# A change to a kernel

A Trainium2 kernel in Tile. Each change is traced through the code before it is run; then its result is given, and at the end why.

## The inputs

From the reference program:

~~~python
kernel_name = 'mk_gnn_resnorm_d2_gnn_r8_10e588'
~~~

The reference program's inputs, by name, type and shape:

~~~text
x: float32 [2500, 256]
src: int32 [82500]
dst: int32 [82500]
edge_type_8: int32 [82500]
edge_weight1: float32 [82500, 1]
L0_gnn_basis: float32 [2, 8, 256, 256]
L0_gnn_coeff: float32 [2, 8, 8]
L0_gnn_bias: float32 [2, 256]
L1_gnn_W_in: float32 [256, 256]
L1_gnn_b_in: float32 [256]
L1_gnn_W_agg: float32 [3, 256, 256]
L1_gnn_W_self: float32 [3, 256, 256]
L1_gnn_b_hid: float32 [3, 256]
L1_gnn_W_out: float32 [256, 256]
L1_gnn_b_out: float32 [256]
~~~

## The kernel

This version passes the check below.

~~~python
import math
from contextlib import ExitStack
import numpy as np
import concourse.bass as bass
import concourse.tile as tile
from concourse import mybir
from concourse._compat import with_exitstack
F32 = mybir.dt.float32
F16 = mybir.dt.float16
I32 = mybir.dt.int32
AF = mybir.ActivationFunctionType
OP = mybir.AluOpType
AX = mybir.AxisListType
PSUM = bass.MemoryType.PSUM
DRAM = bass.MemoryType.DRAM
P = 128
N = 2500
E = 82500
D = 256
R = 8
B = 8
EPS = 1e-5
NCH = -(-E // P)
LAST = E - (NCH - 1) * P
NT = -(-N // P)
TRI = [(0, 7), (2, 12), (5, 16)]
QUI = [(0, 7), (2, 12), (5, 16), (9, 20), (12, 25)]
TW, QW = 16, 25
NTRI, NQUI = NCH // 3, NCH // 5
assert NTRI * 3 == NCH and NQUI * 5 == NCH
GT = 8
NG = -(-NTRI // GT)
NPAD = N + 28
DB = 512
NDB = -(-N // DB)
SC = 32.0
SW = 256.0
MARGIN = 4.8
GA = 15
SA = 8
GAP = 24
LAGA = 26
PARTS = [(0, 6), (6, 12), (12, 16)]
BATCH = [(264, 17), (456, 13), (592, 5)]
def rows_of(t):
    return min(P, N - t * P)
def group_tiles():
    mean = E / N
    def dev(e):
        t = e / E
        return MARGIN * math.sqrt((E - N) * t * (1 - t)) + 40
    lo, hi = [], []
    for g in range(NG):
        e0, e1 = g * GT * 3 * P, min((g + 1) * GT * 3 * P, E) - 1
        lo.append(max(0, math.floor((e0 - dev(e0)) / mean) - 1) // P)
        hi.append((min(N, math.ceil((e1 + dev(e1)) / mean) + 2) - 1) // P)
    return lo, hi
TLO, THI = group_tiles()
NB = len(TRI) + len(QUI) + 1
def shape_constants():
    g = np.arange(NCH) // (GT * 3)
    crow = np.stack([np.array(TLO)[g] * P, np.array(THI)[g] * P])
    p = np.arange(P)
    ccol = np.concatenate([(p % TW)[:, None], (p[:, None] % 16 == np.arange(16)[None, :])], 1)
    cmax = np.array([b for _, b in TRI] + [b for _, b in QUI] + [P])
    cmin = np.array([a for a, _ in TRI] + [a for a, _ in QUI] + [0])
    return crow.astype(np.float32), ccol.astype(np.float32), np.concatenate([cmin, cmax]).astype(np.float32)
def bcast_rows(ap, n):
    return bass.AP(tensor=ap.tensor, offset=ap.offset, ap=[[0, P], [1, n]])
class Steps:
    def __init__(self):
        self.work = {}
        self.now = -1
    def at(self, step, fn, *args):
        assert step > self.now
        self.work.setdefault(step, []).append((fn, args))
    def run_until(self, step):
        while self.now < step:
            self.now += 1
            for fn, args in self.work.pop(self.now, ()):
                fn(*args)
def layernorm(nc, pool, y, n, eps):
    st = pool.tile([P, nc.vector.BN_STATS_DIM], F32, name="st")
    nc.vector.bn_stats(st[:n], y[:n])
    mv = pool.tile([P, nc.vector.BN_AGGR_DIM], F32, name="mv")
    nc.vector.bn_aggr(mv[:n], st[:n])
    sd = pool.tile([P, 1], F32, name="sd")
    nc.scalar.activation(sd[:n], mv[:n, 1:2], AF.Sqrt, bias=eps[:n])
    nc.vector.reciprocal(sd[:n], sd[:n])
    nc.vector.tensor_scalar(y[:n], y[:n], mv[:n, 0:1], sd[:n], op0=OP.subtract, op1=OP.mult)
def general(ctx, tc, x, srcT, dstT, etT, nrmT, basis, coeff, bias, w_in, b_in, w_agg, w_self, b_hid,
            w_out, b_out, out, x_d, h_d, x1_d):
    nc = tc.nc
    one = ctx.enter_context(tc.tile_pool(name="g_one", bufs=1))
    two = ctx.enter_context(tc.tile_pool(name="g_two", bufs=2))
    ps_s = ctx.enter_context(tc.tile_pool(name="g_ps_s", bufs=1, space=PSUM))
    ps_o = ctx.enter_context(tc.tile_pool(name="g_ps_o", bufs=1, space=PSUM))
    H = NT // 2
    iota = one.tile([P, H * P], F32, name="g_iota")
    nc.gpsimd.iota(iota, pattern=[[1, H * P]], base=0, channel_multiplier=0,
                   allow_small_or_imprecise_dtypes=True)
    iop = one.tile([P, 1], F32, name="g_iop")
    nc.gpsimd.iota(iop, pattern=[[0, 1]], base=0, channel_multiplier=1,
                   allow_small_or_imprecise_dtypes=True)
    ident = one.tile([P, P], F32, name="g_ident")
    nc.vector.tensor_scalar(ident, iota[:, :P], iop, None, op0=OP.is_equal)
    eps = one.tile([P, 1], F32, name="g_eps")
    nc.vector.memset(eps, EPS)
    zero = one.tile([P, 2 * D], F32, name="g_zero")
    nc.vector.memset(zero, 0.0)
    ones = one.tile([P, D], F32, name="g_ones")
    nc.vector.memset(ones, 1.0)
    src = one.tile([P, NCH], I32, name="g_src")
    nc.sync.dma_start(src, srcT)
    rel = one.tile([P, NCH], I32, name="g_rel")
    nc.sync.dma_start(rel, etT)
    dst_i = one.tile([P, NCH], I32, name="g_dsti")
    nc.sync.dma_start(dst_i, dstT)
    nrm = one.tile([P, NCH], F32, name="g_nrm")
    nc.sync.dma_start(nrm, nrmT)
    dst = one.tile([P, NCH], F32, name="g_dst")
    nc.vector.tensor_copy(dst, dst_i)
    srcf = one.tile([P, NCH], F32, name="g_srcf")
    nc.vector.tensor_copy(srcf, src)
    srcr = one.tile([P, NCH], I32, name="g_srcr")
    nc.vector.tensor_scalar(srcr, src, float(R), None, op0=OP.mult)
    nc.vector.tensor_add(rel, srcr, rel)
    W0 = one.tile([P, 2, 2, R, D], F32, name="g_W0")
    cb = one.tile([P, B, 2, R], F32, name="g_cb")
    for b in range(B):
        nc.sync.dma_start(cb[:, b], bcast_rows(coeff[16 * b], 2 * R).rearrange("p (l r) -> p l r", l=2))
    for l in range(2):
        for h in range(2):
            for b in range(B):
                bs = two.tile([P, D], F32, name="g_bs")
                nc.sync.dma_start(bs, basis[l, b, h * P:(h + 1) * P])
                for r in range(R):
                    if b == 0:
                        nc.vector.tensor_scalar(W0[:, l, h, r], bs, cb[:, b, l, r:r + 1], None, op0=OP.mult)
                    else:
                        nc.vector.scalar_tensor_tensor(W0[:, l, h, r], bs, cb[:, b, l, r:r + 1], W0[:, l, h, r],
                                                       op0=OP.mult, op1=OP.add)
    mats = [w_in] + [w[l] for l in range(3) for w in (w_agg, w_self)] + [w_out]
    W1 = one.tile([P, len(mats), 2, D], F32, name="g_W1")
    for k, m in enumerate(mats):
        nc.sync.dma_start(W1[:, k], m.rearrange("(h p) o -> p h o", p=P))
    rows = [bias[0], bias[1], b_in, b_hid[0], b_hid[1], b_hid[2], b_out]
    bb = one.tile([P, len(rows), D], F32, name="g_bb")
    for k, m in enumerate(rows):
        nc.sync.dma_start(bb[:, k], bcast_rows(m, D))
    deg = one.tile([P, NT], F32, name="g_deg")
    def transposed(y, n):
        pt = ps_o.tile([P, 2, P], F32, name="g_pt")
        for f in range(2):
            nc.tensor.transpose(pt[:, f, :n], y[:n, f * P:(f + 1) * P], ident[:n, :n])
        yT = two.tile([P, 2, P], F32, name="g_yT")
        nc.vector.tensor_copy(yT[:, :, :n], pt[:, :, :n])
        return yT
    def segment_sum(table, ix, seg, weights, finish):
        for half in range(2):
            acc = ps_s.tile([P, H // 2, 2 * D], F32, name="g_acc")
            for k in range(H // 2):
                nc.tensor.matmul(acc[:, k], zero[:, :P], zero, start=True, stop=False, skip_group_check=True)
            def chunk(c, n):
                m = two.tile([P, 3], F32, name="g_m")
                nc.vector.tensor_scalar(m[:n, 0:1], seg[:n, c], -float(half * H * P), None, op0=OP.add)
                if weights:
                    nc.vector.tensor_copy(m[:n, 1:2], nrm[:n, c])
                else:
                    nc.vector.memset(m[:n, 1:2], 1.0)
                v = ones
                if table is not None:
                    o = two.tile([P, 1], I32, name="g_o")
                    nc.vector.tensor_copy(o[:n], ix[:n, c])
                    v = two.tile([P, D], F32, name="g_v")
                    nc.gpsimd.indirect_dma_start(
                        out=v[:n], out_offset=None, in_=table,
                        in_offset=bass.IndirectOffsetOnAxis(ap=o[:n, 0:1], axis=0))
                S = two.tile([P, H, P], F32, name="g_S")
                nc.vector.tensor_scalar(S[:n].rearrange("p a b -> p (a b)"), iota[:n], m[:n, 0:1], m[:n, 1:2],
                                        op0=OP.is_equal, op1=OP.mult)
                for k in range(H):
                    nc.tensor.matmul(acc[:, k // 2, (k % 2) * D:(k % 2 + 1) * D], S[:n, k], v[:n],
                                     start=False, stop=False, skip_group_check=True)
            with tc.For_i(0, NCH - 1, 1) as i:
                chunk(bass.ds(i, 1), P)
            chunk(slice(NCH - 1, NCH), LAST)
            for k in range(H):
                finish(half * H + k, acc[:, k // 2, (k % 2) * D:(k % 2 + 1) * D])
    def project(h):
        for t in range(NT):
            n = rows_of(t)
            y = two.tile([P, D], F32, name="g_y")
            nc.sync.dma_start(y[:n], h[t * P:t * P + n])
            yT = transposed(y, n)
            xr = two.tile([P, R, D], F32, name="g_xr")
            for r in range(0, R, 2):
                po = ps_o.tile([P, 2, D], F32, name="g_po")
                for q in range(2):
                    for f in range(2):
                        nc.tensor.matmul(po[:n, q], yT[:, f, :n], W0[:, layer, f, r + q], start=(f == 0), stop=(f == 1))
                nc.scalar.copy(xr[:n, r:r + 2], po[:n])
            nc.sync.dma_start(x_d[t * P:t * P + n], xr[:n])
    def product(ins, n, b):
        po = ps_o.tile([P, D], F32, name="g_pm")
        for k, (yT, m) in enumerate(ins):
            for f in range(2):
                nc.tensor.matmul(po[:n], yT[:, f, :n], W1[:, m, f], start=(k + f == 0),
                                 stop=(k == len(ins) - 1 and f == 1))
        z = two.tile([P, D], F32, name="g_z")
        nc.vector.tensor_add(z[:n], po[:n], bb[:n, b])
        return z
    def end_rel(t, acc):
        n = rows_of(t)
        y = two.tile([P, D], F32, name="g_y")
        nc.vector.tensor_add(y[:n], acc[:n], bb[:n, layer])
        if layer == 0:
            nc.scalar.activation(y[:n], y[:n], AF.Relu)
            nc.sync.dma_start(h_d[0][t * P:t * P + n], y[:n])
            return
        xt = two.tile([P, D], F32, name="g_xt")
        nc.sync.dma_start(xt[:n], x[t * P:t * P + n])
        nc.vector.tensor_add(y[:n], y[:n], xt[:n])
        layernorm(nc, two, y, n, eps)
        nc.sync.dma_start(x1_d[t * P:t * P + n], y[:n])
        z = product([(transposed(y, n), 0)], n, 2)
        nc.sync.dma_start(h_d[1][t * P:t * P + n], z[:n])
    for layer in range(2):
        project(h_d[0] if layer else x)
        segment_sum(x_d.rearrange("n r o -> (n r) o"), rel, dst, True, end_rel)
    def end_degree(t, acc):
        nc.vector.tensor_scalar(deg[:, t:t + 1], acc[:, 0:1], 1.0, None, op0=OP.max)
    segment_sum(None, None, srcf, False, end_degree)
    nc.vector.reciprocal(deg, deg)
    def end_mean(t, acc):
        n = rows_of(t)
        y = two.tile([P, D], F32, name="g_y")
        nc.vector.tensor_scalar(y[:n], acc[:n], deg[:n, t:t + 1], None, op0=OP.mult)
        aT = transposed(y, n)
        xt = two.tile([P, D], F32, name="g_xt")
        nc.sync.dma_start(xt[:n], h_d[(layer + 1) % 2][t * P:t * P + n])
        hT = transposed(xt, n)
        z = product([(aT, 1 + 2 * layer), (hT, 2 + 2 * layer)], n, 3 + layer)
        nc.scalar.activation(z[:n], z[:n], AF.Relu)
        if layer < 2:
            nc.sync.dma_start(h_d[layer % 2][t * P:t * P + n], z[:n])
            return
        q = product([(transposed(z, n), 7)], n, 6)
        xt = two.tile([P, D], F32, name="g_xt")
        nc.sync.dma_start(xt[:n], x1_d[t * P:t * P + n])
        nc.vector.tensor_add(q[:n], q[:n], xt[:n])
        layernorm(nc, two, q, n, eps)
        nc.sync.dma_start(out[t * P:t * P + n], q[:n])
    for layer in range(3):
        segment_sum(h_d[(layer + 1) % 2], dst_i, srcf, False, end_mean)
@with_exitstack
def gnn_kernel(ctx, tc, x, srcT, dstT, etT, nrmT, dst3, dst5, dst5q, dstk, crow, ccol, cbnd,
               basis, coeff, bias, w_in, b_in, w_agg, w_self, b_hid, w_out, b_out, out):
    nc = tc.nc
    ctx.enter_context(tc.manual_schedule())
    dram = ctx.enter_context(tc.tile_pool(name="dram", bufs=1, space=DRAM))
    wr_d = dram.tile([2, 2, R, D, D], F16, name="wr_d")
    h1_d = dram.tile([N, D], F32, name="h1_d")
    x1_d = dram.tile([N, D], F32, name="x1_d")
    h2_d = dram.tile([N, D], F32, name="h2_d")
    xr_d = dram.tile([N, R, D], F32, name="xr_d")
    part_d = dram.tile([NDB, 2, P, DB], F32, name="part_d")
    ideg_d = dram.tile([1, N], F32, name="ideg_d")
    fl = ctx.enter_context(tc.tile_pool(name="fl", bufs=1, side="right"))
    NF = 2 * NT + 2 * NB + 1
    ok = fl.tile([P, NF], F32, name="ok")
    bad = fl.tile([P, 1], I32, name="bad")
    with ExitStack() as fast:
        fast_path(fast, tc, x, srcT, dstT, etT, nrmT, dst3, dst5, dst5q, dstk, crow, ccol, cbnd,
                  basis, coeff, bias, w_in, b_in, w_agg, w_self, b_hid, w_out, b_out, out,
                  wr_d, h1_d, x1_d, part_d, ideg_d, ok)
    with tc.tile_pool(name="end", bufs=1) as end, tc.tile_pool(name="ps_end", bufs=1, space=PSUM) as ps_end:
        one = end.tile([P, P], F32, name="one")
        nc.vector.memset(one, 1.0)
        s = end.tile([P, 1], F32, name="s")
        nc.vector.reduce_sum(s, ok, axis=AX.X)
        ps = ps_end.tile([P, 1], F32, name="ps")
        nc.tensor.matmul(ps, one, s, start=True, stop=True)
        nc.vector.tensor_scalar(bad, ps, float(2 * N + P * 2 * NB + NDB), None, op0=OP.not_equal)
    v = nc.values_load(bad[0:1, 0:1], min_val=0, max_val=1)
    with tc.If(v > 0):
        with ExitStack() as gctx:
            general(gctx, tc, x, srcT, dstT, etT, nrmT, basis, coeff, bias, w_in, b_in, w_agg, w_self, b_hid,
                    w_out, b_out, out, xr_d, [h1_d, h2_d], x1_d)
def fast_path(ctx, tc, x, srcT, dstT, etT, nrmT, dst3, dst5, dst5q, dstk, crow, ccol, cbnd,
              basis, coeff, bias, w_in, b_in, w_agg, w_self, b_hid, w_out, b_out, out,
              wr_d, h1_d, x1_d, part_d, ideg_d, ok):
    nc = tc.nc
    keep = ctx.enter_context(tc.tile_pool(name="keep", bufs=1, side="right"))
    AT = keep.tile([P, NT, NPAD], F16, name="AT")
    ATz = AT.rearrange("p a b -> p (a b)").bitcast(F32)
    const = ctx.enter_context(tc.tile_pool(name="const", bufs=1))
    l0 = ctx.enter_context(ExitStack())
    edge = l0.enter_context(tc.tile_pool(name="edge", bufs=1))
    idx = edge.tile([P, NCH], I32, name="idx")
    HEAD = 48
    nc.sync.dma_start(idx[:, :HEAD], srcT[:, :HEAD])
    ident = const.tile([P, P], F32, name="ident")
    iota = const.tile([P, P], F32, name="iota")
    nc.gpsimd.iota(iota, pattern=[[1, P]], base=0, channel_multiplier=0,
                   allow_small_or_imprecise_dtypes=True)
    iop = const.tile([P, 1], F32, name="iop")
    nc.gpsimd.iota(iop, pattern=[[0, 1]], base=0, channel_multiplier=1,
                   allow_small_or_imprecise_dtypes=True)
    ccs = const.tile([P, 17], F32, name="ccs")
    eps = const.tile([P, 1], F32, name="eps")
    ones = const.tile([P, P], F16, name="ones")
    id16 = const.tile([P, P], F16, name="id16")
    one_r = const.tile([1, P], F32, name="one_r")
    gpool = l0.enter_context(tc.tile_pool(name="gpool", bufs=GA + 2))
    spool = l0.enter_context(tc.tile_pool(name="spool", bufs=SA + 4))
    apool = l0.enter_context(tc.tile_pool(name="apool", bufs=2))
    rpool = l0.enter_context(tc.tile_pool(name="rpool", bufs=2))
    ps_a = l0.enter_context(tc.tile_pool(name="ps_a", bufs=2, space=PSUM))
    ps_t = l0.enter_context(tc.tile_pool(name="ps_t", bufs=1, space=PSUM))
    ps_acc = l0.enter_context(tc.tile_pool(name="ps_acc", bufs=3, space=PSUM))
    nrm = edge.tile([P, NCH], F32, name="nrm")
    key = edge.tile([P, NCH], F32, name="key")
    bk = edge.tile([P, NG], F32, name="bk")
    bias_r = edge.tile([1, 2, D], F32, name="bias_r")
    W = edge.tile([P, 2, 2, R, D], F16, name="W")
    l01 = ExitStack()
    build = l01.enter_context(tc.tile_pool(name="build", bufs=1))
    bwork = l01.enter_context(tc.tile_pool(name="bwork", bufs=8))
    ps_b = l01.enter_context(tc.tile_pool(name="ps_b", bufs=2, space=PSUM))
    iota16 = build.tile([P, NT * 13], F16, name="iota16")
    nc.gpsimd.iota(iota16, pattern=[[1, NT * 13]], base=0, channel_multiplier=0,
                   allow_small_or_imprecise_dtypes=True)
    sl = build.tile([P, NCH], F32, name="sl")
    keyA = build.tile([P, NCH], F32, name="keyA")
    bq = build.tile([1, NQUI], I32, name="bq")
    bmx = build.tile([P, NB], F32, name="bmx")
    bmn = build.tile([P, NB], F32, name="bmn")
    gathered = {}
    def gather(layer, c, table):
        n = P if c < NCH - 1 else LAST
        g = gpool.tile([P, D], F32, name="g")
        nc.gpsimd.indirect_dma_start(
            out=g[:n], out_offset=None, in_=table,
            in_offset=bass.IndirectOffsetOnAxis(ap=idx[:n, c:c + 1], axis=0))
        gathered[layer, c] = g
    for c in range(GA):
        gather(0, c, x)
    steps = Steps()
    prep_ctx = ExitStack()
    prep = prep_ctx.enter_context(tc.tile_pool(name="prep", bufs=1))
    ti = prep.tile([P, NCH], I32, name="ti")
    tj = prep.tile([P, NCH], I32, name="tj")
    tb = prep.tile([P, NCH], I32, name="tb")
    rel3 = prep.tile([P, NCH], F32, name="rel3")
    def keys(c0, c1):
        s = slice(c0, c1)
        nc.sync.dma_start(ti[:, s], dstT[:, s])
        nc.sync.dma_start(tb[:, s], bcast_rows(dst3[c0:c1], c1 - c0))
        nc.sync.dma_start(tj[:, s], etT[:, s])
        nc.sync.dma_start(nrm[:, s], nrmT[:, s])
        if c0:
            nc.sync.dma_start(idx[:, s], srcT[:, s])
    def keys_1(c0, c1):
        s = slice(c0, c1)
        nc.vector.tensor_sub(rel3[:, s], ti[:, s], tb[:, s])
        for j, (a, b) in enumerate(TRI):
            s = slice(c0 + j, c1, 3)
            nc.vector.tensor_scalar(key[:, s], tj[:, s], float(b - a), float(a), op0=OP.mult, op1=OP.subtract)
        s = slice(c0, c1)
        nc.vector.tensor_add(key[:, s], key[:, s], rel3[:, s])
    keys(0, HEAD)
    nc.sync.dma_start(ccs, ccol)
    nc.vector.tensor_scalar(ident, iota, iop, None, op0=OP.is_equal)
    nc.vector.tensor_copy(id16, ident)
    keys_1(0, HEAD)
    nc.vector.memset(eps, EPS)
    nc.vector.memset(ones, 1.0)
    nc.vector.memset(one_r, 1.0)
    nc.vector.memset(ok, 0.0)
    cf = prep.tile([P, 2, R], F32, name="cf")
    nc.scalar.dma_start(cf.rearrange("p l r -> p (l r)"), coeff)
    mix = prep.tile([P, 2, R, 16], F32, name="mix")
    nc.vector.tensor_mul(mix, cf[:, :, :, None].to_broadcast([P, 2, R, 16]),
                         ccs[:, None, None, 1:17].to_broadcast([P, 2, R, 16]))
    def w_load(l, q):
        bs = prep.tile([P, 2, D], F32, name="bs", bufs=4)
        nc.sync.dma_start(bs, basis[l].rearrange("b (i k) o -> (b i) k o", k=16)[:, 2 * q:2 * q + 2])
        return bs
    def w_mix(l, q, bs, pool, name):
        wo = prep.tile([P, 2, 2, D], F16, name="wo", bufs=2)
        pw = pool.tile([P, 2, D], F32, name=name)
        nc.tensor.matmul(pw, mix[:, l].rearrange("p r i -> p (r i)"), bs, start=True, stop=True)
        nc.scalar.mul(wo[:, 0], pw, SW)
        nc.vector.scalar_tensor_tensor(wo[:, 1], pw, SW, wo[:, 0], op0=OP.mult, op1=OP.subtract)
        nc.scalar.dma_start(wr_d[l].rearrange("t r (i k) o -> (r i) t k o", k=16)[:, :, 2 * q:2 * q + 2], wo)
    def load_w(l):
        for t in range(2):
            for h in range(2):
                nc.sync.dma_start(W[:, t, h], wr_d[l, t, :, h * P:(h + 1) * P].rearrange("r p o -> p r o"))
    bss = [w_load(0, q) for q in range(4)]
    keys(HEAD, NCH)
    def w_first(q):
        w_mix(0, q, bss[q], ps_b, "pb")
        if q < 4:
            bss.append(w_load(0, q + 4))
        if q == 7:
            load_w(0)
    for q in range(8):
        steps.at(3 + 2 * q, w_first, q)
    tk = prep.tile([P, NG], I32, name="tk")
    def keys_2():
        keys_1(HEAD, NCH)
    def keys_3():
        nc.sync.dma_start(tk, dstk)
        nc.sync.dma_start(tb, bcast_rows(dst5, NCH))
        nc.sync.dma_start(bq, dst5q)
        nc.sync.dma_start(bias_r, bias[None])
    def keys_4():
        nc.vector.tensor_scalar(tj, idx, 127, None, op0=OP.bitwise_and)
        nc.vector.tensor_copy(sl, tj)
        nc.vector.tensor_scalar(tj, idx, 7, None, op0=OP.logical_shift_right)
        nc.vector.tensor_sub(rel3, ti, tb)
        for j, (a, b) in enumerate(QUI):
            s = slice(j, NCH, 5)
            nc.vector.tensor_scalar(keyA[:, s], tj[:, s], float(b - a), float(a), op0=OP.mult, op1=OP.subtract)
        nc.vector.tensor_add(keyA, keyA, rel3)
        nc.vector.tensor_copy(bk, tk)
        nc.vector.tensor_scalar(bk, bk, ccs[:, 0:1], None, op0=OP.add)
    def check_row(row):
        nc.sync.dma_start(tb if row is dst3 else tb.bitcast(F32), bcast_rows(row, NCH))
    def check(k, m, k_max=None, k_min=None):
        for j in range(m):
            v = rel3[:, j:NCH:m]
            if k_max is not False:
                nc.vector.tensor_reduce(bmx[:, k + j:k + j + 1], v, axis=AX.X, op=OP.max)
            if k_min is not False:
                nc.vector.tensor_reduce(bmn[:, k + j:k + j + 1], v, axis=AX.X, op=OP.min)
    def checks(k):
        if k == 0:
            check(3, 5)
            check_row(dst3)
        elif k == 1:
            nc.vector.tensor_sub(rel3, ti, tb)
            check(0, 3)
            check_row(crow[0])
        elif k == 2:
            nc.vector.tensor_sub(rel3, ti, tb.bitcast(F32))
            check(8, 1, k_max=False)
            check_row(crow[1])
        elif k == 3:
            nc.vector.tensor_sub(rel3, ti, tb.bitcast(F32))
            check(8, 1, k_min=False)
            bnd = prep.tile([P, 2 * NB], F32, name="bnd")
            nc.sync.dma_start(bnd, bcast_rows(cbnd, 2 * NB))
            nc.vector.tensor_tensor(ok[:, 2 * NT:2 * NT + NB], bmn, bnd[:, :NB], op=OP.is_ge)
            nc.vector.tensor_tensor(ok[:, 2 * NT + NB:2 * NT + 2 * NB], bmx, bnd[:, NB:], op=OP.is_lt)
    NZ = NT * NPAD // 2
    ZA = 16
    def zero(k):
        n = NZ // ZA
        (nc.vector.memset(ATz[:, k * n:(k + 1) * n], 0.0) if k % 3 == 2 else
         nc.scalar.memzero(ATz[:, k * n:(k + 1) * n]))
    for k in range(ZA):
        steps.at(1 + 2 * k, zero, k)
    steps.at(4, keys_2)
    steps.at(8, keys_3)
    steps.at(20, keys_4)
    w2 = []
    for q in range(8):
        t = 24 * (q + 7) + 13
        steps.at(t - 6, lambda q=q: w2.append(w_load(1, q)))
        steps.at(t, lambda q=q: w_mix(1, q, w2[q], ps_t, "pt"))
    for k in range(4):
        steps.at(400 + 8 * k, checks, k)
    steps.at(430, prep_ctx.close)
    pbs, ohs_, ohd_ = {}, {}, {}
    def count_hot(c):
        n = P if c < NCH - 1 else LAST
        a, b = QUI[c % 5]
        w = b - a
        ohs_[c] = ohs = bwork.tile([P, P], F16, name="ohs")
        nc.vector.tensor_scalar(ohs[:n], iota16[:n, :P], sl[:n, c:c + 1], None, op0=OP.is_equal)
        ohd_[c] = ohd = bwork.tile([P, NT * 13], F16, name="ohd")
        nc.vector.tensor_scalar(ohd[:n, :NT * w], iota16[:n, :NT * w], keyA[:n, c:c + 1], None, op0=OP.is_equal)
    def count_mm(c):
        n = P if c < NCH - 1 else LAST
        q, j = divmod(c, 5)
        a, b = QUI[j]
        if j == 0:
            pbs[q] = ps_b.tile([P, NT, QW], F32, name="pb")
        nc.tensor.matmul(pbs[q][:, :, a:b], ohs_.pop(c)[:n],
                         ohd_.pop(c)[:n, :NT * (b - a)].rearrange("p (s d) -> p s d", s=NT),
                         start=(j == 0), stop=(j == 4), skip_group_check=True)
    def count_add(q):
        v = nc.vector.value_load(bq[0:1, q:q + 1], min_val=0, max_val=N)
        s = AT[:, :, bass.ds(v, QW)]
        nc.vector.tensor_add(s, s, pbs.pop(q))
    for c in range(NCH):
        steps.at(c + LAGA, count_hot, c)
        steps.at(c + LAGA + 3, count_mm, c)
        if c % 5 == 4:
            steps.at(c + LAGA + 5, count_add, c // 5)
    tiles_of, first_group, last_group = [], {}, {}
    for g in range(NG):
        tiles_of.append(range(TLO[g], THI[g] + 1))
        for t in tiles_of[-1]:
            first_group.setdefault(t, g)
            last_group[t] = g
    def l0_layer(layer, s0, table, finalize):
        acc, agg, S_, psA_ = {}, {}, {}, {}
        def hot(c):
            n = P if c < NCH - 1 else LAST
            a, b = TRI[c % 3]
            S_[c] = S = spool.tile([P, R * 11], F32, name="S")
            nc.vector.tensor_scalar(S[:n, :R * (b - a)], iota[:n, :R * (b - a)], key[:n, c:c + 1],
                                    nrm[:n, c:c + 1], op0=OP.is_equal, op1=OP.mult)
        def scatter(c):
            n = P if c < NCH - 1 else LAST
            k, j = divmod(c, 3)
            a, b = TRI[j]
            g, bank, bt = k // GT, k // 2, k % 2
            if k % GT == 0 and j == 0:
                agg[g] = apool.tile([P, 2, 2 * R, P], F16, name="agg")
            if bt == 0 and j == 0:
                psA_[bank] = ps_a.tile([P, 2 * R, 2 * TW], F32, name="psA")
            G, S = gathered.pop((layer, c)), S_.pop(c)
            for h in range(2):
                nc.tensor.matmul(psA_[bank][:, h * R:(h + 1) * R, bt * TW + a:bt * TW + b], G[:n, h * P:(h + 1) * P],
                                 S[:n, :R * (b - a)].rearrange("p (r d) -> p r d", r=R),
                                 start=(bt == 0 and j == 0 and h == 0), stop=(j == 2), skip_group_check=True)
            if j == 2 and (bt == 1 or k == NTRI - 1):
                o = (k % GT - bt) * TW
                hi, lo = [agg[g][:, q, :, o:o + (bt + 1) * TW] for q in range(2)]
                ps = psA_.pop(bank)[:, :, :(bt + 1) * TW]
                nc.scalar.mul(hi, ps, SC)
                nc.vector.scalar_tensor_tensor(lo, ps, SC, hi, op0=OP.mult, op1=OP.subtract)
        def transform(g, part, m, st):
            if part == 0:
                st["pt"] = ps_t.tile([P, D], F32, name="pt")
            for i in range(part * 4, part * 4 + 4):
                for q, t in ((0, 0), (0, 1), (1, 0)):
                    nc.tensor.matmul(st["pt"][:m], agg[g][:, q, i, :m], W[:, t, i // R, i % R],
                                     start=(i == 0 and q == t), stop=(i == 2 * R - 1 and q == 1))
            if part == 3:
                agg.pop(g)
        def select(g, m, st):
            for t in tiles_of[g]:
                st[t] = sel = rpool.tile([P, P], F32, name="sel", bufs=3)
                nc.vector.tensor_scalar(sel[:m], iota[:m], bk[:m, g:g + 1], -float(P * t),
                                        op0=OP.subtract, op1=OP.is_equal)
        def rows(g, m, st):
            st["rows"] = rpool.tile([P, D], F32, name="rows", bufs=3)
            nc.scalar.mul(st["rows"][:m], st["pt"][:m], 1.0 / (SC * SW))
        def spread(g, m, st):
            for t in tiles_of[g]:
                if g == first_group[t]:
                    acc[t] = ps_acc.tile([P, D], F32, name="acc")
                    nc.tensor.matmul(acc[t], one_r, bias_r[:, layer], start=True, stop=False)
                nc.tensor.matmul(acc[t], st[t][:m], st["rows"][:m], start=False, stop=(g == last_group[t]))
        for c in range(NCH):
            s = s0 + c
            if c + GA < NCH:
                steps.at(s, gather, layer, c + GA, table)
            if c + SA < NCH:
                steps.at(s, hot, c + SA)
            steps.at(s, scatter, c)
        end = 0
        for g in range(NG):
            m = min(GT, NTRI - g * GT) * TW
            e = s0 + min((g + 1) * GT * 3, NCH) - 1
            if g == 0 and layer == 0:
                e += 8
            st = {}
            for part in range(4):
                steps.at(e + 5 + part, transform, g, part, m, st)
            steps.at(e + 6, select, g, m, st)
            steps.at(e + 9, rows, g, m, st)
            steps.at(e + 11, spread, g, m, st)
            for t in tiles_of[g]:
                if g == last_group[t]:
                    end = max(end, finalize(e + 12, t, acc))
        return hot, end
    def finish_1(s, t, acc):
        n = rows_of(t)
        def a():
            h = rpool.tile([P, D], F32, name="rows", bufs=3)
            nc.scalar.activation(h[:n], acc.pop(t)[:n], AF.Relu)
            nc.sync.dma_start(h1_d[t * P:t * P + n], h[:n])
        steps.at(s, a)
        return s
    hot, end1 = l0_layer(0, 0, x, finish_1)
    for c in range(SA):
        hot(c)
    S1 = NCH + GAP
    assert end1 < S1 - 2
    steps.run_until(end1)
    hp = ctx.enter_context(tc.tile_pool(name="hp", bufs=1, side="right"))
    hl = [hp.tile([P, NT, 2, D], F16, name="hl0"), None]
    bh = hp.tile([P, 3, 2], F32, name="bh")
    Wm = [hp.tile([P, 2, 2, 2, D], F16, name="Wm0"), None]
    l02 = ExitStack()
    env = {}
    def open_2():
        l01.close()
        env["one"] = l02.enter_context(tc.tile_pool(name="l02a", bufs=1))
        env["work"] = l02.enter_context(tc.tile_pool(name="work", bufs=2))
        env["ps_m"] = l02.enter_context(tc.tile_pool(name="ps_m", bufs=1, space=PSUM))
        env["ps_p"] = l02.enter_context(tc.tile_pool(name="ps_p", bufs=1, space=PSUM))
        env["Win"] = Win = env["one"].tile([P, 2, D], F32, name="Win")
        nc.sync.dma_start(Win, w_in.rearrange("(h p) o -> p h o", p=P))
        env["bin"] = bin_r = env["one"].tile([1, D], F32, name="bin_r")
        nc.sync.dma_start(bin_r, b_in[None])
        env["bo"] = bo_bc = env["one"].tile([P, D], F32, name="bo_bc")
        nc.sync.dma_start(bo_bc, bcast_rows(b_out, D))
    def layernorm(pool, y, n, okc, low):
        st = pool.tile([P, nc.vector.BN_STATS_DIM], F32, name="st")
        nc.vector.bn_stats(st[:n], y[:n])
        mv = pool.tile([P, nc.vector.BN_AGGR_DIM], F32, name="mv")
        nc.vector.bn_aggr(mv[:n], st[:n])
        sd = pool.tile([P, 1], F32, name="sd")
        nc.scalar.activation(sd[:n], mv[:n, 1:2], AF.Sqrt, bias=eps[:n])
        nc.vector.tensor_scalar(ok[:n, okc:okc + 1], mv[:n, 1:2], 2.0 ** -10 if low else 1e30, None,
                                op0=OP.is_gt if low else OP.is_lt)
        def rest():
            nc.vector.reciprocal(sd[:n], sd[:n])
            nc.vector.tensor_scalar(y[:n], y[:n], mv[:n, 0:1], sd[:n], op0=OP.subtract, op1=OP.mult)
        return rest
    def finish_2(s, t, acc):
        n = rows_of(t)
        d0 = t * P
        st = {}
        def fetch():
            st["x"] = xt = env["work"].tile([P, D], F32, name="xt")
            nc.sync.dma_start(xt[:n], x[d0:d0 + n])
        def a():
            work = env["work"]
            st["y"] = y = work.tile([P, D], F32, name="y")
            nc.vector.tensor_add(y[:n], acc.pop(t)[:n], st["x"][:n])
            st["ln"] = layernorm(work, y, n, t, True)
        def b():
            st["ln"]()
        def c():
            st["pT"] = pT = env["ps_m"].tile([P, 2, P], F32, name="pm")
            for f in range(2):
                nc.tensor.transpose(pT[:, f, :n], st["y"][:n, f * P:(f + 1) * P], ident[:n, :n])
        def d():
            st["xT"] = xT = env["work"].tile([P, 2, P], F32, name="xT")
            nc.scalar.copy(xT[:, :, :n], st["pT"][:, :, :n])
        def e():
            st["ph"] = ph = env["ps_m"].tile([P, D], F32, name="pm")
            nc.tensor.matmul(ph[:n], one_r[:, :n], env["bin"], start=True, stop=False)
            for f in range(2):
                nc.tensor.matmul(ph[:n], st["xT"][:, f, :n], env["Win"][:, f], start=False, stop=(f == 1))
        def f():
            nc.scalar.mul(hl[0][:n, t, 0], st["ph"][:n], SC)
        def g():
            nc.vector.scalar_tensor_tensor(hl[0][:n, t, 1], st["ph"][:n], SC, hl[0][:n, t, 0],
                                           op0=OP.mult, op1=OP.subtract)
        def end():
            nc.vector.tensor_add(st["y"][:n], st["y"][:n], env["bo"][:n])
            nc.sync.dma_start(x1_d[d0:d0 + n], st["y"][:n])
        for (t0, t1), (start, _) in zip(PARTS, BATCH):
            assert not t0 <= t < t1 or s + 6 < S1 + start, (t, s + 6 - S1)
        steps.at(s - 3, fetch)
        for k, fn in enumerate((a, b, c, d, e, f, g, end)):
            steps.at(s + k, fn)
        return s + 7
    def flip(i, j0):
        js = range(j0, min(j0 + 4, NT))
        ni, nj = rows_of(i), min(4 * P, N - j0 * P)
        px = env["ps_p"].tile([P, 2, 4, P], F16, name="pp")
        for k, j in enumerate(js):
            n = rows_of(j)
            nc.tensor.transpose(px[:n, 0, k, :ni], AT[:ni, i, j * P:j * P + n], id16[:ni, :ni])
            if j != i:
                nc.tensor.transpose(px[:ni, 1, k, :n], AT[:n, j, i * P:i * P + ni], id16[:n, :n])
        full = nj // P
        if full:
            nc.scalar.copy(AT[:, j0:j0 + full, i * P:i * P + ni], px[:, 0, :full, :ni])
        if nj % P:
            n = nj % P
            nc.scalar.copy(AT[:n, j0 + full, i * P:i * P + ni], px[:n, 0, full, :ni])
        o = P if i == j0 else 0
        if nj > o:
            nc.scalar.copy(AT[:ni, i, j0 * P + o:j0 * P + nj],
                           px[:ni, 1].rearrange("p k n -> p (k n)")[:, o:nj])
    def degree(j):
        d0, w = j * DB, min(DB, N - j * DB)
        pd = env["ps_m"].tile([P, DB], F32, name="pm")
        for s in range(NT):
            nc.tensor.matmul(pd[:, :w], ones, AT[:, s, d0:d0 + w], start=(s == 0), stop=(s == NT - 1))
        dg = env["work"].tile([P, DB], F32, name="old")[:1]
        nc.scalar.copy(dg[:, :w], pd[:1, :w])
        nc.vector.tensor_scalar(dg[:, :w], dg[:, :w], 1.0, None, op0=OP.max)
        mx = env["work"].tile([1, 1], F32, name="mx")
        nc.vector.tensor_reduce(mx, dg[:, :w], axis=AX.X, op=OP.max)
        okd = env["work"].tile([1, 1], F32, name="okd")
        nc.vector.tensor_scalar(okd, mx, 2048.0, None, op0=OP.is_lt)
        c = 2 * NT + 2 * NB
        nc.vector.tensor_add(ok[:1, c:c + 1], ok[:1, c:c + 1], okd)
        nc.vector.reciprocal(dg[:, :w], dg[:, :w])
        nc.sync.dma_start(ideg_d[:, d0:d0 + w], dg[:, :w])
    def early(b, u):
        j, h = divmod(u, 2)
        d0, w = j * DB, min(DB, N - j * DB)
        t0, t1 = PARTS[b]
        st = {}
        def mm(ts, first, last):
            if first:
                st["p"] = env["ps_p"].tile([P, DB], F32, name="pp")
                if b:
                    st["old"] = env["work"].tile([P, DB], F32, name="old")
                    nc.sync.dma_start(st["old"][:, :w], part_d[j, h, :, :w])
            for t in ts:
                for q in range(2):
                    nc.tensor.matmul(st["p"][:, :w], hl[0][:, t, q, h * P:(h + 1) * P], AT[:, t, d0:d0 + w],
                                     start=(t == t0 and q == 0), stop=(t == t1 - 1 and q == 1))
        def fin():
            new = st["old"] if b else env["work"].tile([P, DB], F32, name="old")
            if b:
                nc.vector.tensor_add(new[:, :w], st["p"][:, :w], new[:, :w])
            else:
                nc.vector.tensor_copy(new[:, :w], st["p"][:, :w])
            nc.sync.dma_start(part_d[j, h, :, :w], new[:, :w])
        s, gap = BATCH[b]
        s += S1 + u * gap
        half = (t0 + t1) // 2
        steps.at(s, mm, range(t0, half), True, False)
        steps.at(s + 1, mm, range(half, t1), False, True)
        steps.at(s + 3, fin)
    steps.at(NCH + LAGA + 8, open_2)
    def split_w(pool, name, m, dst, bufs=2):
        wt = pool.tile([P, 2 * D], F32, name=name, bufs=bufs).rearrange("p (h o) -> p h o", h=2)
        nc.sync.dma_start(wt, m.rearrange("(h p) o -> p h o", p=P))
        nc.scalar.mul(dst[:, 0], wt, SW)
        nc.vector.scalar_tensor_tensor(dst[:, 1], wt, SW, dst[:, 0], op0=OP.mult, op1=OP.subtract)
    def scale_bias():
        with nc.allow_non_contiguous_dma(reason="bias vectors by partition"):
            nc.sync.dma_start(bh, b_hid.rearrange("l (h p) -> p l h", p=P))
        nc.vector.tensor_scalar(bh, bh, SC, None, op0=OP.mult)
    steps.at(S1 + 42, scale_bias)
    for k, m in enumerate((w_self[0], w_agg[0])):
        steps.at(S1 + 30 + 6 * k, lambda k=k, m=m: split_w(env["work"], "old", m, Wm[0][:, k]))
    s = S1 + 16
    for i in range(NT):
        for j0 in range(i, NT, 4):
            steps.at(s, flip, i, j0)
            s += 4
    assert s <= S1 + BATCH[0][0]
    for j in range(NDB):
        steps.at(S1 + 24 * (10 + j) + 20, degree, j)
    for b in range(len(PARTS)):
        for u in range(2 * NDB):
            early(b, u)
    load_w(1)
    for c in range(GA):
        gather(1, c, h1_d)
    hot, end2 = l0_layer(1, S1, h1_d, finish_2)
    for c in range(SA):
        hot(c)
    steps.run_until(max(end2, max(steps.work)))
    l02.close()
    l0.close()
    lp = ctx.enter_context(tc.tile_pool(name="lp", bufs=1))
    lw = ctx.enter_context(tc.tile_pool(name="lw", bufs=2))
    ps_g = ctx.enter_context(tc.tile_pool(name="ps_g", bufs=2, space=PSUM))
    ps_w = ctx.enter_context(tc.tile_pool(name="ps_w", bufs=2, space=PSUM))
    ps_x = ctx.enter_context(tc.tile_pool(name="ps_x", bufs=2, space=PSUM))
    hl[1] = lp.tile([P, NT, 2, D], F16, name="hl1")
    Wm[1] = lp.tile([P, 5, 2, 2, D], F16, name="Wm1")
    hT = lp.tile([P, 2, 2, NT * P], F16, name="hT")
    more_w = [w_self[1], w_agg[1], w_self[2], w_agg[2], w_out]
    def weights(k):
        return Wm[0][:, k] if k < 2 else Wm[1][:, k - 2]
    def first_hT(t):
        n = rows_of(t)
        px = ps_x.tile([P, 2, 2, P], F16, name="px")
        for q in range(2):
            for f in range(2):
                nc.tensor.transpose(px[:, q, f, :n], hl[0][:n, t, q, f * P:(f + 1) * P], id16[:n, :n])
        (nc.scalar.copy if t % 2 else nc.vector.tensor_copy)(hT[:, :, :, t * P:t * P + n], px[:, :, :, :n])
    class Block:
        def __init__(self, l, d0, w):
            self.l, self.d0, self.w = l, d0, w
            self.first = PARTS[-1][1] if l == 0 else 0
            self.tiles = range(d0 // P, -(-(d0 + w) // P))
        def fetch(self):
            w, d0 = self.w, self.d0
            self.idg = lw.tile([P, DB], F32, name="idg")
            nc.sync.dma_start(self.idg[:, :w], bcast_rows(ideg_d[0, d0:d0 + w], w))
            self.old = []
            if self.l == 0:
                for h in range(2):
                    old = lw.tile([P, DB], F32, name="tmp", bufs=5)
                    nc.sync.dma_start(old[:, :w], part_d[d0 // DB, h, :, :w])
                    self.old.append(old)
            self.x1 = {}
        def fetch_x1(self):
            if self.l == 2:
                for t in self.tiles:
                    n = rows_of(t)
                    self.x1[t] = xr = lw.tile([P, DB], F32, name="tmp", bufs=5)[:, :D]
                    nc.sync.dma_start(xr[:n], x1_d[t * P:t * P + n])
        def aggregate(self, ss):
            if ss[0] == self.first:
                self.pg = ps_g.tile([P, 2, DB], F32, name="pg")
            for s in ss:
                k = rows_of(s)
                for h in range(2):
                    for q in range(2):
                        nc.tensor.matmul(self.pg[:, h, :self.w], hl[self.l % 2][:k, s, q, h * P:(h + 1) * P],
                                         AT[:k, s, self.d0:self.d0 + self.w],
                                         start=(s == self.first and q == 0), stop=(s == NT - 1 and q == 1))
        def mean(self):
            w = self.w
            self.agh = lw.tile([P, 2, 2, DB], F16, name="agh")
            ags = []
            for h in range(2):
                ags.append(lw.tile([P, DB], F32, name="ag"))
                ag = ags[h][:, :w]
                if self.old:
                    nc.vector.tensor_add(ag, self.pg[:, h, :w], self.old[h][:, :w])
                    nc.vector.tensor_mul(ag, ag, self.idg[:, :w])
                else:
                    nc.vector.tensor_mul(ag, self.pg[:, h, :w], self.idg[:, :w])
                nc.scalar.copy(self.agh[:, 0, h, :w], ag)
            for h in range(2):
                nc.vector.tensor_sub(self.agh[:, 1, h, :w], ags[h][:, :w], self.agh[:, 0, h, :w])
        def weigh(self, o):
            l, w, s = self.l, self.w, slice(self.d0, self.d0 + self.w)
            pw = ps_w.tile([P, DB], F32, name="pw")
            k = 0
            for mat, mov in ((2 * l, hT[:, :, :, s]), (2 * l + 1, self.agh[:, :, :, :w])):
                for f in range(2):
                    for a, b in ((0, 0), (0, 1), (1, 0)):
                        nc.tensor.matmul(pw[:, :w], weights(mat)[:, a, f, o * P:(o + 1) * P], mov[:, b, f],
                                         start=(k == 0), stop=(k == 11))
                        k += 1
            h32 = lw.tile([P, DB], F32, name="h32")
            nc.scalar.activation(h32[:, :w], pw[:, :w], AF.Relu, bias=bh[:, l, o:o + 1], scale=1.0 / SW)
            self.h32 = getattr(self, "h32", []) + [h32]
        def store_h(self):
            w, s = self.w, slice(self.d0, self.d0 + self.w)
            for o in range(2):
                nc.scalar.copy(hT[:, 0, o, s], self.h32[o][:, :w])
                nc.vector.tensor_sub(hT[:, 1, o, s], self.h32[o][:, :w], hT[:, 0, o, s])
        def turn(self, t):
            n = rows_of(t)
            if self.l < 2:
                px = ps_x.tile([P, 2, 2, P], F16, name="px")
                for q in range(2):
                    for f in range(2):
                        nc.tensor.transpose(px[:n, q, f], hT[:, q, f, t * P:t * P + n], id16)
                (nc.scalar.copy if t % 2 else nc.vector.tensor_copy)(
                    hl[(self.l + 1) % 2][:n, t], px[:n].rearrange("p q f n -> p q (f n)"))
                return
            px = ps_x.tile([P, D], F32, name="px")
            k = 0
            for f in range(2):
                for a, b in ((0, 0), (1, 0), (0, 1)):
                    nc.tensor.matmul(px[:n], hT[:, a, f, t * P:t * P + n], weights(6)[:, b, f],
                                     start=(k == 0), stop=(k == 5))
                    k += 1
            xr = self.x1[t]
            nc.vector.scalar_tensor_tensor(xr[:n], px[:n], 1.0 / (SC * SW), xr[:n], op0=OP.mult, op1=OP.add)
            layernorm(lw, xr, n, NT + t, False)()
            nc.sync.dma_start(out[t * P:t * P + n], xr[:n])
    blocks = [Block(l, d0, min(DB, N - d0)) for l in range(3) for d0 in range(0, N, DB)]
    blocks[-1:] = [Block(2, 2048, 256), Block(2, 2304, 128), Block(2, 2432, N - 2432)]
    blocks[0].fetch()
    def weigh_0(bl):
        bl.fetch_x1()
        bl.weigh(0)
    def weigh_1(bl):
        bl.weigh(1)
        bl.store_h()
    def follow(bl):
        return [lambda: weigh_0(bl), lambda: weigh_1(bl)] + [lambda t=t: bl.turn(t) for t in bl.tiles]
    first = blocks[:NDB]
    for t in first[0].tiles:
        first_hT(t)
    for j, bl in enumerate(first):
        blocks[j + 1].fetch()
        bl.aggregate(range(bl.first, NT))
        if j + 1 < NDB:
            for t in first[j + 1].tiles:
                first_hT(t)
        bl.mean()
        ws = follow(first[j - 1])[:2] if j >= 1 else [None] * 2
        ts = follow(first[j - 2])[2:] if j >= 2 else [None] * 4
        for fn in (ws[0], ts[0], ts[1], ws[1], ts[2], ts[3]):
            if fn:
                fn()
        split_w(lw, "tmp", more_w[j], Wm[1][:, j], 5)
    side = follow(first[3])[2:] + follow(first[4])
    after = {10: [2, 2, 1, 1, 0, 1, 1, 2, 0, 0], 6: [0, 1, 1, 0, 1, 1, 1, 1, 0, 0]}
    for i in range(NDB, len(blocks)):
        bl = blocks[i]
        if i + 1 < len(blocks):
            blocks[i + 1].fetch()
        counts = after.get(len(side), [0] + [1] * 9)
        for k in range(NT // 2):
            bl.aggregate(range(2 * k, 2 * k + 2))
            for _ in range(counts[k]):
                if side:
                    side.pop(0)()
        assert not side
        bl.mean()
        side = follow(bl)
    for fn in side:
        fn()
_INS = ['L0_gnn_basis', 'L0_gnn_coeff', 'L0_gnn_bias', 'L1_gnn_W_in', 'L1_gnn_b_in', 'L1_gnn_W_agg',
        'L1_gnn_W_self', 'L1_gnn_b_hid', 'L1_gnn_W_out', 'L1_gnn_b_out']
def kernel(**inputs):
    import concourse.bacc as _bacc
    import concourse.tile as _tile
    from concourse import mybir as _mybir
    from concourse.bass_utils import run_bass_kernel_spmd as _run
    nc = _bacc.Bacc("TRN2", target_bir_lowering=False, num_devices=1)
    arrays, args = {}, []
    def give(name, a):
        a = np.ascontiguousarray(a)
        arrays[f"in_{name}_dram"] = a
        args.append(nc.dram_tensor(f"in_{name}_dram", a.shape, _mybir.dt.from_np(a.dtype), kind="ExternalInput").ap())
    def columns(name, fill):
        a = np.asarray(inputs[name]).reshape(E)
        if fill:
            a = np.concatenate([a, np.repeat(a[-1:], NCH * P - E)])
        else:
            a = np.pad(a, (0, NCH * P - E))
        return a.reshape(NCH, P)
    give("x", inputs["x"])
    dst = columns("dst", True)
    give("src", columns("src", False).T)
    give("dst", dst.T)
    give("edge_type_8", columns("edge_type_8", False).T)
    give("edge_weight1", columns("edge_weight1", False).T)
    first = dst[:, 0]
    give("dst3", np.repeat(first[::3], 3))
    give("dst5", np.repeat(first[::5], 5))
    give("dst5q", first[::5][None])
    tri = np.concatenate([first[::3], np.repeat(first[-1:], NG * GT - NTRI)])
    give("dstk", np.repeat(tri.reshape(NG, GT), TW, axis=1).T)
    for name, a in zip(("crow", "ccol", "cbnd"), shape_constants()):
        give(name, a)
    for name in _INS:
        a = np.asarray(inputs[name])
        if name == 'L0_gnn_coeff':
            a = np.repeat(a.transpose(2, 0, 1).reshape(B, 2 * R), 16, axis=0)
        give(name, a)
    o = nc.dram_tensor("out_0_dram", (N, D), F32, kind="ExternalOutput").ap()
    with _tile.TileContext(nc) as tc:
        gnn_kernel(tc, *args, o)
    r = _run(nc, [arrays], core_ids=[0])
    return r.results[0]["out_0_dram"]
~~~

## The check

Each version is built for the chip and then run in the instruction-level simulator with its race detector on. The run must end, and the outputs must be finite and agree with the reference within bounds. A version can fail by a data race, a semaphore race, a deadlock, NaN or inf, wrong values, a read of memory that it has not written, or a refusal by the build. The simulator fills memory that was never written with NaN and refuses most reads of bytes that still belong to an earlier tile. Tile gives a tile its slot at its first write; tiles of one tag take their slots in the order in which the code first writes them, while other ready work may be reordered; a deadlock over slots is found when the kernel is built.

## Change 1, to the kernel above

~~~diff
--- before.py
+++ after.py
@@ -661,11 +661,11 @@
             nc.vector.tensor_add(st["y"][:n], st["y"][:n], env["bo"][:n])
             nc.sync.dma_start(x1_d[d0:d0 + n], st["y"][:n])
         for (t0, t1), (start, _) in zip(PARTS, BATCH):
-            assert not t0 <= t < t1 or s + 6 < S1 + start, (t, s + 6 - S1)
+            assert not t0 <= t < t1 or s + 11 < S1 + start, (t, s + 11 - S1)
         steps.at(s - 3, fetch)
-        for k, fn in enumerate((a, b, c, d, e, f, g, end)):
+        for k, fn in zip((0, 1, 5, 6, 7, 9, 10, 11), (a, b, c, d, e, f, g, end)):
             steps.at(s + k, fn)
-        return s + 7
+        return s + 11
     def flip(i, j0):
         js = range(j0, min(j0 + 4, NT))
         ni, nj = rows_of(i), min(4 * P, N - j0 * P)
~~~

### Trace

1. The diff, in order.
 - The assert compares `s + 11` instead of `s + 6` with `S1 + start`; it concerns `hl[0]` and `early`.
 - The eight stages of `finish_2` move from steps s..s+7 to s+0, 1, 5, 6, 7, 9, 10, 11. They touch, among others, `work` tags y, xT, xt, st, sd, mv (two slots each), `ps_m` tag pm (`bufs=1`), `hl[0]`, `x1_d` and `ok`.
 - The return value becomes `s + 11`, which feeds `end2`.

2. Base numbers. NCH = 645, NTRI = 215 and NG = 27. In layer 1, `e = s0 + 24(g+1) - 1`, and `finalize(e + 12, ...)` gives s = S1 + 24g + 35. Group 26 ends at chunk 644, so its s is S1 + 656.

3. Can the new assert fire at build?
 - Tile 5 (rows 640..767): TLO[8] gives (24576 - 661)/33 ≈ 724, tile 5; TLO[9] gives about 817, tile 6. Its last group is 8, s = S1 + 227, and 238 < 264.
 - Tile 11: g = 16 gives about 1468 and g = 17 about 1561, so the last group is 16. s = S1 + 419, and 430 < 456.
 - Tile 15: g = 22 gives about 2030 and g = 23 about 2125, so the last group is 22. s = S1 + 563, and 574 < 592.
 The assert holds, and `hl[0]` is written in trace order before `early` reads it.

4. Do the two-slot tags in `work` overflow? The tile y now lives from s to s+11, and xt from s-3 to s. Groups lie 24 steps apart, 21 before the last. Tiles 18 and 19 both end in group 26 (TLO[26] ≈ 2410 // 128 = 18), so two y tiles are live and two slots hold them. This closes.

5. In group 26, does the one-slot tag pm cycle? PE writes pT18, pT19, ph18 and ph19. pT19 waits for the ACT copy d18, which needs pT18 only. ph19 waits for f18 on ACT and g18 on DVE; f18 needs ph18 only, and g18 needs ph18 and what f18 writes to `hl[0]`. On ACT the order is d18, d19, f18, f19; on DVE it is g18, g19. Nothing earlier on any queue waits for something later in a circle. This closes.

6. Who else takes pm? `degree` does: `pd = env["ps_m"].tile([P, DB], F32, name="pm")`, set by `steps.at(S1 + 24 * (10 + j) + 20, degree, j)`. That gives S1+260, 284, 308, 332 and 356. Before the change, for g = 9 (s = S1+251), pT was written at 253, ph at 255, read by f at 256 and by g at 257. The slot was free before 260.

7. The same group after the change: c at 256, d at 257, e (writes ph) at 258, f at 260, g at 261, end at 262. A tile does end there: tile 6 covers rows 768..895, TLO[9] is 6 and TLO[10] gives about 909, tile 7; so `last_group[6]` is 9. Step 260 now holds both `degree(0)` and f.

8. Which comes first inside step 260? `Steps.at` appends, and the `degree` loop runs before `l0_layer(1, S1, h1_d, finish_2)`, so `degree(0)` is traced ahead of f.
 - PE: the `pd` matmuls first write the single pm slot, so they wait for the readers of ph, which are f and g.
 - ACT: `nc.scalar.copy(dg[:, :w], pd[:1, :w])` waits for those matmuls and stands ahead of f, `nc.scalar.mul(hl[0][:n, t, 0], st["ph"][:n], SC)`.
 - DVE: the `OP.max` on dg waits for that copy and stands ahead of g at 261.

9. Does anything break the circle? The Trainium skill's PSUM page states that the ScalarE and VectorE queues are strict FIFO, so f cannot pass the waiting copy. The circle is copy → `pd` matmuls → slot release → f → behind the copy. DVE closes a second one through g. Only moving f ahead of the copy when the order is fixed would avoid it. The kernel enters `tc.manual_schedule()` and lays out stages by step, which points to traced order.

10. Other j: f lands on 24(g+1)+20 for every g, exactly the grid of `degree`, so groups 10..13 that finish a tile repeat the collision.

11. Weighing: no new operand, shape or space use appears, and values would be unchanged if the work ran. The first fault met is the circular wait over the one pm slot at S1+260, found at the build. The remaining doubt is whether ready work is reordered past the copy. The forecast is a deadlock.

Verdict before the run: it deadlocks (chance of passing: 14 in 100).

### Result

The version deadlocked.

~~~text
DeadlockException: Deadlock detected!
Tile pm_15847 (needed by I-15848, InstMatmult from kernel.py::692) is waiting for a slot of tag 'pm' (without tag= or offset=, a tile's tag is its name) of pool 'ps_m' (bufs=1); all of that tag's slots are held by pm_15835.
Tile g_15896 (needed by I-15899, InstDMACopy from kernel.py::343) is waiting for a slot of tag 'g' (without tag= or offset=, a tile's tag is its name) of pool 'gpool' (bufs=17); all of that tag's slots are held by g_15640, g_15666, g_15687, g_15714, g_15726, g_15734, g_15746, g_15768, g_15779, g_15787, g_15795, g_15803, g_15814, g_15826, g_15839, g_15878, g_15887.
If the tiles on a line above must be live at the same time, raise bufs= for their tag or give some of them another tag.
  line 953, in kernel: with _tile.TileContext(nc) as tc:
~~~

## Trying a fix

Steps 6 to 9 found this. The waiting pm_15847 is the degree tile pd, written by the matmul at kernel.py::692; pm_15835 is tile 6's ph, still held for f and g. The full gpool line likely follows from the stall. degree must be traced after g.

~~~diff
--- before.py
+++ after.py
@@ -750,5 +750,5 @@
     assert s <= S1 + BATCH[0][0]
     for j in range(NDB):
-        steps.at(S1 + 24 * (10 + j) + 20, degree, j)
+        steps.at(S1 + 24 * (10 + j) + 22, degree, j)
     for b in range(len(PARTS)):
         for u in range(2 * NDB):
~~~

degree now falls on S1+262, 286, 310, 334 and 358. The readers f and g of each ph of groups 9 to 13 lie at offsets 20 and 21 of the 24-step grid, and the next pT at 16, so no pm tile is open across degree. It shares a step with end, which takes no pm. Flips finish at S1+252, and old is first held across steps at S1+456. A hidden fault elsewhere in the stretched stages is the small remaining risk. Chance of passing: 93 in 100.

The patched version passed the check.

The run confirms that `+ 22` removes the circular wait with all eight stretched stages kept; it was not run on a chip. This is a cure, not added order: `degree` only starts two steps later and gives up no part of the change. Tracing `degree` after g is one way and not the only one: a step after the last flip and before c writes the next pT, such as S1+254 for `degree(0)`, also finds no `pm` tile open; that was not run. A second `pm` slot would not fit, since `ps_a`, `ps_t`, `ps_acc`, `ps_m` and `ps_p` already take 2 + 1 + 3 + 1 + 1 of the eight PSUM banks.

## Why change 1 failed

The rule is that under `tc.manual_schedule()` work which needs a one-slot tag, traced between a tile's write and its last read, deadlocks if a read still to come stands behind that work or behind something that waits for it. Here f stands behind the copy of `pd` on ScalarE, and g behind the `OP.max` on VectorE. In group 26, pT19 is also traced before the last read of pT18, but d18 waits for nothing that depends on pT19, so that is safe (step 5). It comes from the code's step order and the message; strict FIFO on ScalarE and VectorE comes from the Trainium skill's PSUM page. Before the change the same `degree` line was safe, because f and g of group 9 ran at S1+256 and S1+257.

On a chip. The build stops while the instructions are being ordered, so no program exists and nothing reaches a chip.

The trace in hindsight. The forecast of a deadlock was right. Steps 7 and 8 decided it and hold: f and `degree(0)` share step 260, and `degree` is traced first. Step 9 inferred traced order from `tc.manual_schedule()` and the layout of stages by step; the held `pm` slot in the message bears that out. Its sentence that only moving f ahead of the copy would avoid the circle is false: g would still stand behind the `OP.max` on VectorE, and the patch moves `degree` instead. Step 10's "for every g" is too wide: group 26 has s = S1+656, so its f falls on S1+665, off that grid. The later collisions were not reached by the failing run; the patched version shifts those `degree` calls too.

To carry over. When stages that read a one-slot PSUM tile are moved later in a step table, list every other user of that tag. For each one traced between the tile's write and its last read, check that no read still to come stands behind it or behind work that waits for it; in the same step, the order of the `steps.at` calls decides.
